# A change to a kernel

A Trainium2 kernel in raw Bass. Each change is traced through the code before it is run; then its result is given, and at the end why.

## The inputs

From the reference program:

~~~python
kernel_name = 'mk_seq_preln_d1_jaxref_r8_dae108'
_drawn_inputs = setup_inputs
def setup_inputs(seed: int=0):
    np.random.seed(seed)
    _w = jnp.asarray
    def _L0_attn_setup():
        import jax, jax.numpy as jnp
        import numpy as np
        HIDDEN = 512
        HEADS = 32
        D_K = HIDDEN // HEADS
        key = jax.random.key(seed)
        ks = jax.random.split(key, 5)
        scale = 1.0 / np.sqrt(HIDDEN)
        x = jax.random.normal(ks[0], (2, 256, HIDDEN), dtype=jnp.float32)
        w_q = jax.random.uniform(ks[1], (HIDDEN, HIDDEN), jnp.float32, -scale, scale)
        w_k = jax.random.uniform(ks[2], (HIDDEN, HIDDEN), jnp.float32, -scale, scale)
        w_v = jax.random.uniform(ks[3], (HIDDEN, HIDDEN), jnp.float32, -scale, scale)
        w_o = jax.random.uniform(ks[4], (HIDDEN, HIDDEN), jnp.float32, -scale, scale)
        return {'x': x, 'w_q': w_q, 'w_k': w_k, 'w_v': w_v, 'w_o': w_o}
    _L0_attn_in = _L0_attn_setup()
    def _L0_ffn_setup():
        import jax, jax.numpy as jnp
        import numpy as np
        H, F, E, K = (512, 800, 8, 2)
        B, S = (1, 64)
        key = jax.random.key(seed)
        k0, k1, k2, k3, k4 = jax.random.split(key, 5)
        x = jax.random.normal(k0, (B, S, H), dtype=jnp.float32)
        gate_w = jax.random.normal(k1, (E, H), dtype=jnp.float32) * 0.02
        w1 = jax.random.normal(k2, (E, F, H), dtype=jnp.float32) * 0.02
        w3 = jax.random.normal(k3, (E, F, H), dtype=jnp.float32) * 0.02
        w2 = jax.random.normal(k4, (E, H, F), dtype=jnp.float32) * 0.02
        return {'x': x, 'gate_w': gate_w, 'w1': w1, 'w2': w2, 'w3': w3}
    _L0_ffn_in = _L0_ffn_setup()
    _d = {'L0_attn_x': _L0_attn_in['x'], 'L0_attn_w_q': _L0_attn_in['w_q'], 'L0_attn_w_k': _L0_attn_in['w_k'], 'L0_attn_w_v': _L0_attn_in['w_v'], 'L0_attn_w_o': _L0_attn_in['w_o'], 'L0_ffn_gate_w': _L0_ffn_in['gate_w'], 'L0_ffn_w1': _L0_ffn_in['w1'], 'L0_ffn_w2': _L0_ffn_in['w2'], 'L0_ffn_w3': _L0_ffn_in['w3']}
    _x0 = _d['L0_attn_x']
    _d['L0_attn_x'] = jax.random.normal(jax.random.fold_in(jax.random.key(seed), 1), (2, 512, 512), dtype=_x0.dtype)
    del _x0
    return _d
def setup_inputs(seed=0):
    import zlib
    import numpy as np
    out = dict(_drawn_inputs(seed))
    spreads = {}
    factors = {'L0_attn_w_q': 5.831,
     'L0_attn_w_k': 4.907,
     'L0_attn_w_v': 3.023,
     'L0_attn_w_o': 3.0,
     'L0_ffn_gate_w': 3.956,
     'L0_ffn_w1': 3.502,
     'L0_ffn_w2': 3.421,
     'L0_ffn_w3': 3.413}
    for name, (base, spread) in spreads.items():
        noise = np.random.default_rng([zlib.crc32(name.encode()), seed]).standard_normal(out[name].shape)
        drawn = base * np.exp(spread * noise) if base else spread * noise
        out[name] = jnp.asarray(drawn.astype(out[name].dtype))
    for name, factor in factors.items():
        out[name] = (out[name] * factor).astype(out[name].dtype)
    return out
~~~

## The kernel

This version passes the check below. Parts that the changes do not touch are left out, as marked.

~~~python
import concourse.bass as bass
from concourse import mybir
from contextlib import ExitStack
P = 128
B, S, HID = 2, 512, 512
NH, D = 32, 16
T = B * S
NT = T // P
TPB = S // P
HC = HID // P
E, F, TOPK = 8, 800, 2
FC = -(-F // P)
# ... lines 13 to 20 left out
BLOCK = 32
RING = 4
SUBS = 3
CAP_0 = 2 * P
CAP = 302
# ... lines 26 to 29 left out
MT = E + EXTRA
THIRDS = sum(c > 2 * P for c in CAPS)
LAST = E - 1
AHEAD = 28
# ... lines 34 to 39 stand in the diff
LOADS = ((0, 2), (2, 4), (4, NU))
W13 = (FC - 1) * UNIT + TUNIT
PARTS = 3
EPS = 1e-5
def moe_layer(nc: bass.Bass, x, wq, wk, wv, wo, gw, w13, w2, w2t, out):
    f32, f32r, bf16 = mybir.dt.float32, mybir.dt.float32r, mybir.dt.bfloat16
    fp16 = mybir.dt.float16
    i32, u32 = mybir.dt.int32, mybir.dt.uint32
    ALU, ACT, AX = mybir.AluOpType, mybir.ActivationFunctionType, mybir.AxisListType
    xn2_dram = nc.dram_tensor("xn2_rows", [1 + T, HID], f32, kind="Internal").ap()
    ctx = ExitStack()
    with ctx:
        def sem(name):
            return ctx.enter_context(nc.semaphore(name))
        def sb(c, name, shape, dt=f32):
            return c.enter_context(nc.sbuf_tensor(name, shape, dt))
        ident = sb(ctx, "ident", [P, P])
# ... lines 57 to 62 left out
        neg_max = sb(ctx, "neg_max", [P, 2, BLOCK], f32r)
        max_rows = sb(ctx, "max_rows", [P, 2, BLOCK], f32r)
# ... lines 65 to 68 left out
        full_at = sb(ctx, "full_at", [P, E, SUBS])
        key_bias = sb(ctx, "key_bias", [P, E])
        cap_bias = sb(ctx, "cap_bias", [P, E])
        row_of = sb(ctx, "row_of", [P, P])
        tokens_0 = sb(ctx, "tokens_0", [P, NT])
        from_row_0 = sb(ctx, "from_row_0", [P, 2], u32)
# ... lines 75 to 80 stand in the diff
        q_lo = sb(proj, "q_lo", [P, NT, S], f32r)
        k_hi = sb(proj, "k_hi", [P, NT, S], f32r)
        k_lo = sb(proj, "k_lo", [P, NT, S], f32r)
# ... lines 84 to 94 left out
        w_hi, w_lo = zip(*((sb(pro, f"w{n}_hi", [P, HC, HID], f32r), sb(pro, f"w{n}_lo", [P, HC, HID], f32r))
# ... lines 96 to 129 left out
        xn2 = sb(ctx, "xn2", [P, NT, HID])
# ... lines 131 to 133 left out
        xg, y_sb = xn2[:, 0:SUBS, :], xn2[:, SUBS:2 * SUBS, :]
        yT = x1[:, :, :].rearrange("p t h -> p (t h)")[:, 0:HC * CAP].rearrange("p (h t) -> p h t", h=HC)
        xgT_hi = sb(ctx, "xgT_hi", [P, HC, CAP], f32r)
        xgT_lo = sb(ctx, "xgT_lo", [P, HC, CAP], f32r)
# ... lines 138 to 142 left out
        second = sb(ctx, "second", [P, NT])
# ... lines 144 to 163 left out
        first = sb(ctx, "first", [P, E])
# ... lines 165 to 181 left out
        weight_of = sb(ctx, "weight_of", [P, TOPK, NT, PARTS, NSUB], bf16)
        w_rest = sb(ctx, "w_rest", [P, 2, TOPK, NT])
        weight_parts = sb(ctx, "weight_parts", [P, PARTS, NSUB])
# ... lines 185 to 194 stand in the diff
        more_i = sb(ctx, "more_i", [P, 1], i32)
        new_f = sb(ctx, "new_f", [P, MT])
        new_i = sb(ctx, "new_i", [P, MT], i32)
        ps4 = ctx.enter_context(nc.psum_tensor("ps4", [P, 4, 512], f32))
        ps2 = ctx.enter_context(nc.psum_tensor("ps2", [P, 2, 512], f32))
        ps_o = ctx.enter_context(nc.psum_tensor("ps_o", [P, 512], f32))
        ps_m = ctx.enter_context(nc.psum_tensor("ps_m", [P, 512], f32))
        banks = [ps4[:, i, :] for i in range(4)] + [ps2[:, i, :] for i in range(2)] + [ps_o[:, :], ps_m[:, :]]
# ... lines 203 to 215 left out
        s_const = sem("s_const")
# ... lines 217 to 239 left out
        s_zero, s_zt = sem("s_zero"), sem("s_zt")
# ... lines 241 to 245 left out
        s_hot, s_inv, s_where = sem("s_hot"), sem("s_inv"), sem("s_where")
# ... lines 247 to 250 left out
        s_w2 = sem("s_w2")
        s_hi13, s_lo13 = sem("s_hi13"), sem("s_lo13")
        s_hi2 = sem("s_hi2")
# ... lines 254 to 259 stand in the diff
        s_down, s_yt, s_yr, s_ye = (sem(n) for n in ("s_down", "s_yt", "s_yr", "s_ye"))
# ... lines 261 to 267 stand in the diff
                jobs += [("t", b, i) for i in range(TPB)]
            jobs += [(kind, b, i) for kind in "qk" for i in range(HC)]
            if b == 0:
# ... lines 271 to 317 left out
        def subs_of(i):
            return -(-cap_of(i) // P)
        def rows_of_sub(i, m):
            return min(P, cap_of(i) - m * P)
        def thirds(i):
            return sum(subs_of(n) == SUBS for n in range(i)) if isinstance(i, int) else THIRDS
        def subs_ahead(i):
            return 2 * i + thirds(i)
        def sub_at(i):
            return SUBS * i if isinstance(i, int) else 2 * (i - E) + MORE_AT
        def by_rows(i):
            return subs_of(i) == 2
        def rows_tiles(i):
            return sum(by_rows(n) for n in range(i)) if isinstance(i, int) else i - THIRDS
        def downs_done(eng, i):
            if not isinstance(i, int) or i and by_rows(i - 1):
                eng.wait_ge(s_last, 2 * rows_tiles(i))
            elif i:
                eng.wait_ge(s_down, HC * thirds(i))
        def y_bank(i, m):
# ... lines 338 to 343 stand in the diff
            return (ps_m[:, :], ps2[:, 0, :], ps2[:, 1, :])[m] if isinstance(i, int) and i == 0 else (
                ps_m[:, :], ps_o[:, :])[m % 2]
        def max_bank(g, what):
# ... lines 347 to 355 left out
        lg_banks = (ps_o[:, :], ps4[:, 2, :], ps4[:, 3, :])
        block = ctx.enter_context(nc.Block())
        @block.sync
        def _(sp):
# ... lines 360 to 365 left out
            sp.dma_start(w_raw[0][:, :, P:HID], wq_c[:, :, P:HID]).then_inc(s_w[0], 16)
# ... lines 367 to 372 left out
            sp.dma_start(xn2_dram[0:1, :], rec_row[0:1, :]).then_inc(s_rows, 16)
# ... lines 374 to 388 left out
            for s in range(-4, NG + 2):
# ... lines 390 to 405 left out
                if 0 <= g < NG:
                    half, c = g % 2, g // 2
# ... lines 408 to 467 left out
            for b in range(B):
                sp.wait_ge(s_xn2, TPB * (b + 1))
                sp.dma_start(xn2_dram[1:1 + T, :].rearrange("(n p) h -> p n h", p=P)[:, b * TPB:(b + 1) * TPB, :],
                             xn2[:, b * TPB:(b + 1) * TPB, :]).then_inc(s_rows, 16)
            for m in range(subs_of(0)):
                sp.wait_ge(s_xg[m], 16)
# ... lines 474 to 482 left out
            for m in range(SUBS):
                sp.wait_ge(s_add[m], 16 * landed(E, m))
        @block.gpsimd
        def _(pool):
            pool.memset(idle_b[:, :], 1.0).then_inc(s_idle, 1)
            pool.memset(ident[:, :], 0.0).then_inc(s_zero, 1)
# ... lines 489 to 492 left out
            pool.affine_select(out=ident[:, :], in_=ident[:, :], compare_op=ALU.not_equal, fill=1.0,
                               base=0, pattern=[[-1, P]], channel_multiplier=1).then_inc(s_const, 1)
            pool.affine_select(out=before_b[:, :], in_=before_b[:, :], compare_op=ALU.is_gt, fill=0.0,
                               base=0, pattern=[[1, P]], channel_multiplier=-1).then_inc(s_const, 1)
            pool.memset(ones_b[:, :], 1.0).then_inc(s_const, 1)
            pool.wait_ge(s_xn, TPB)
            pool.memset(v_ones[:, :, :, :, 1], 1.0).then_inc(s_const, 1)
# ... lines 500 to 502 left out
            pool.iota(e_of[:, :, :], pattern=[[0, NT], [1, E]], base=0, channel_multiplier=0,
                      allow_small_or_imprecise_dtypes=True).then_inc(s_const, 1)
            pool.iota(tile_of[:, :, :], pattern=[[1, E], [0, E]], base=0, channel_multiplier=0,
                      allow_small_or_imprecise_dtypes=True).then_inc(s_const, 1)
            pool.iota(row_of[:, :], pattern=[[1, P]], base=0, channel_multiplier=0,
                      allow_small_or_imprecise_dtypes=True).then_inc(s_const, 1)
            pool.iota(sub_of[:, :], pattern=[[1, NSUB]], base=0, channel_multiplier=0,
                      allow_small_or_imprecise_dtypes=True).then_inc(s_const, 1)
            pool.iota(full_at[:, :, :], pattern=[[0, E], [CAP_MORE, SUBS]], base=0, channel_multiplier=0,
                      allow_small_or_imprecise_dtypes=True).then_inc(s_const, 1)
            pool.iota(key_bias[:, 1:E], pattern=[[-1, E - 1]], base=E - 1, channel_multiplier=0,
                      allow_small_or_imprecise_dtypes=True).then_inc(s_const, 1)
            pool.memset(key_bias[:, 0:1], float(2 * E * T)).then_inc(s_const, 1)
            pool.memset(cap_bias[:, 1:E], float(CAP + STEP)).then_inc(s_const, 1)
            pool.memset(cap_bias[:, 0:1], float(CAP_0)).then_inc(s_const, 1)
            pool.iota(token_parts[:, 0, :, :], pattern=[[0, TOPK], [P, NT]], base=0, channel_multiplier=0,
                      allow_small_or_imprecise_dtypes=True).then_inc(s_const, 1)
            pool.iota(token_parts[:, 1, :, :], pattern=[[0, TOPK], [0, NT]], base=1, channel_multiplier=1,
                      allow_small_or_imprecise_dtypes=True).then_inc(s_const, 1)
            pool.iota(dump_1[:, 0:SUBS * LAST].rearrange("p (t m) -> p t m", m=SUBS), pattern=[[0, LAST], [P, SUBS]],
                      base=T + 1, channel_multiplier=1, allow_small_or_imprecise_dtypes=True).then_inc(s_const, 1)
# ... lines 524 to 531 stand in the diff
            prepare(1)
            pool.wait_ge(s_job, n_of["k", 1, HC - 1] + 1)
            prepare(2)
            pool.wait_ge(s_job, len(jobs))
            prepare(3)
            for c in range(NG // 2 - 1):
# ... lines 538 to 544 left out
                pool.tensor_tensor(o_lo[:, c, :], o_all[:, c, :], o_hi[:, c, :].bitcast(f32),
                                   ALU.subtract).then_inc(s_ol, 1)
                if c == 4:
# ... lines 548 to 550 left out
                    for n in range(HC):
                        pool.wait_ge(s_woh, n + 1)
                        pool.tensor_tensor(wo_lo[:, n, :], wo_sb[:, n, :], wo_hi[:, n, :].bitcast(f32),
                                           ALU.subtract).then_inc(s_wol, 1)
            pool.wait_ge(s_pv, 2 * TPB * NG)
            pool.memset(w2_sb[:, FC - 1, :], 0.0).then_inc(s_tail, 1)
            def gather(at, i):
                for m in range(subs_of(i)):
                    rows = rows_of_sub(i, m)
                    pool.indirect_dma_start(
                        out=xg[0:rows, m, :], out_offset=None, in_=xn2_dram[:, :],
                        in_offset=bass.IndirectOffsetOnAxis(ap=at[0:rows, m:m + 1], axis=0)).then_inc(s_xg[m], 16)
            def rows_in(i, count):
# ... lines 564 to 571 stand in the diff
                pool.wait_ge(s_now, count)
                for m in range(n):
                    rows = rows_of_sub(i, m)
                    pool.wait_ge(s_ye, subs_ahead(i) + m + 1)
                    pool.tensor_tensor(carrier[:, m:m + 1], dump_1[:, 0:1], dump_1[:, 0:1], ALU.add)
                    pool.indirect_dma_start(
                        out=out[:, :], out_offset=bass.IndirectOffsetOnAxis(ap=to_now[0:rows, m:m + 1], axis=0),
                        in_=y_sb[0:rows, m, :], in_offset=None, compute_op=ALU.add).then_inc(s_add[m], 16)
            def added(i):
                for m in range(SUBS):
                    count = landed(i, m)
                    if not (isinstance(count, int) and count == 0):
                        pool.wait_ge(s_add[m], 16 * count)
# ... lines 585 to 609 stand in the diff
            def three(o, x_hi, x_lo, w_hi, w_lo, start, stop):
                pe.matmul(o, x_hi, w_hi, start=start, stop=False)
                pe.matmul(o, x_hi, w_lo, start=False, stop=False)
# ... lines 613 to 635 left out
            def scores(g, u):
# ... lines 637 to 641 left out
                kc, half = divmod(u, 2)
# ... lines 643 to 678 left out
            for n, (kind, b, i) in enumerate(jobs[:-1]):
# ... lines 680 to 693 left out
                else:
                    which = "qkv".index(kind)
                    at = slice(i * P, (i + 1) * P)
                    opening = kind == "q" and (b, i) in ((0, 0), (0, 1), (1, 0))
# ... lines 698 to 771 left out
            def turned(t):
# ... lines 773 to 834 left out
            for t in range(NT):
                last = pe.matmul(ps2[:, 0, 0:E], ones_b[:, :], pk[:, t * E:(t + 1) * E],
# ... lines 837 to 845 left out
            def slots():
                for k in range(TOPK):
                    pe.wait_ge(s_hot, k + 1)
                    for t in range(NT):
# ... lines 850 to 855 stand in the diff
                    for t in range(NT):
                        last = pe.matmul(ps_m[:, 0:PARTS * NSUB], row_hot[:, k, t, :],
# ... lines 858 to 873 stand in the diff
                                                       (w13_hi, xgT_lo, s_xl, s_xl_0)):
                    pe.wait_ge(ready, 1)
                    pe.wait_ge(ready_0, 1)
                    for c in range(HC):
                        if c == HC // 2:
                            pe.wait_ge(ready, subs_of(0))
                        last = pe.matmul(ps4[:, 0, 0:cap], w_part[:, c * P:(c + 1) * P], x_part[:, c, 0:cap],
                                         start=(w_part is w13_hi and x_part is xgT_hi and c == 0),
                                         stop=(x_part is xgT_lo and c == HC - 1))
                return last
            def up(i):
                cap = cap_of(i)
                first = isinstance(i, int) and i == 0
                second = isinstance(i, int) and i == 1
                if not first:
                    pe.wait_ge(s_xl, subs_ahead(i) + subs_of(i))
# ... lines 890 to 895 stand in the diff
                        rows_out(i - 1)
                    pe.wait_ge(s_lo13, NU * i + u + 1)
                    if u == 0 and not first:
# ... lines 899 to 902 left out
                    if u < NU - 1:
                        for half, done in ((0, s_ug), (1, s_up)):
                            if u >= 2:
                                pe.wait_ge((s_silu, s_act)[half], NU * i + u - 1)
                            if first and u == half == 0:
                                last = first_products(cap)
                            for c in range(HC if not first or u or half else 0):
# ... lines 910 to 922 left out
            def rows_out(i):
                pe.wait_ge(s_yt, HC * (thirds(i) + 1))
                for m in range(subs_of(i)):
                    rows = rows_of_sub(i, m)
# ... lines 927 to 930 left out
            def down(i, h):
                first = isinstance(i, int) and i == 0
                if h >= 2:
                    pe.wait_ge(s_yt, HC * thirds(i) + h - 1)
                elif not first:
                    pe.wait_ge(s_ye, subs_ahead(i - 1) + min(h + 2, subs_of(i - 1)))
                cap = cap_of(i)
                for c in range(FC - 1):
                    if h == 0 and c in (0, FC // 2):
                        pe.wait_ge(s_lo2[c // (FC // 2)], i + 1)
# ... lines 941 to 945 left out
                    if h == 1 and c == FC - 3:
# ... lines 947 to 951 left out
            def down_tail(i, h, cap):
                pe.matmul(ps2[:, h % 2, 0:cap], w2_hi[0:STACK, FC - 1, h * P:(h + 1) * P], act_hi[0:STACK, FC - 1, 0:cap],
                          start=False, stop=True).then_inc(s_down, 1)
            def down_rows(i, m):
                n = rows_of_sub(i, m)
                rows = slice(m * P, m * P + n)
                for c in range(FC - 1):
                    if m == 0 and c in (0, FC // 2):
# ... lines 960 to 966 stand in the diff
            def down_rows_tail(i, m):
                n = rows_of_sub(i, m)
                if m == 0:
                    pe.wait_ge(s_al, NU * (i + 1))
                    pe.wait_ge(s_lo2[2], i + 1)
                pe.matmul(y_bank(i, m)[0:n, :], act_hi[0:STACK, FC - 1, m * P:m * P + n], w2_hi[0:STACK, FC - 1, :],
# ... lines 973 to 979 stand in the diff
                    if follows:
                        rows_in(i + 1, 0)
                    down_rows(i, 0)
                    if follows:
                        rows_in(i + 1, 1)
                    down_rows_tail(i, 0)
                    down_rows(i, 1)
# ... lines 987 to 994 stand in the diff
            keep_warm(ps4[:, 1, :], 4)
# ... lines 996 to 1003 stand in the diff
                step(i)
            n = tiles_taken(pe)
            with pe.Fori(E, MT) as i:
                with pe.If(i < n):
                    for m in range(2):
                        rows_in(i, m)
                    step(i)
        @block.scalar
        def _(a):
# ... lines 1013 to 1015 left out
            def weights(which):
                a.wait_ge(s_w[which], 16)
                at = slice(P if which == 0 else 0, HID)
                a.activation(w_hi[which][:, :, at], w_raw[which][:, :, at], ACT.Copy).then_inc(s_wh, 1)
# ... lines 1020 to 1022 left out
            a.activation(w_hi[0][:, :, 0:P], w_raw[0][:, :, 0:P], ACT.Copy).then_inc(s_wqh, 1)
            for n, (kind, b, i) in enumerate(jobs[:-1]):
# ... lines 1025 to 1031 left out
                if kind == "t":
                    a.activation(xnT_hi[:, :, i * P:(i + 1) * P], o.rearrange("p (c t) -> p c t", c=HC),
                                 ACT.Copy).then_inc(s_ja, 1)
                elif kind == "v":
                    a.activation(v_ones[:, b * TPB + i, :, :, 0], o.rearrange("p (h d) -> p h d", d=D),
                                 ACT.Copy).then_inc(s_ja, 1)
                else:
                    hi = q_hi if kind == "q" else k_hi
                    a.activation(hi[:, b * HC + i, :], o, ACT.Copy).then_inc(s_ja, 1)
            def raw_out(g, q0, q1):
# ... lines 1042 to 1045 left out
                a.activation(o_raw[:, g % 2, q0:q1], ps_o[:, q0:q1],
                             ACT.Copy).then_inc(s_or, 2 if q1 - q0 == S else 1)
            whole = [b for at, b in steps if at is None]
            for b in range(TPB * (NG + 1)):
# ... lines 1050 to 1052 left out
                if (s, p) == (0, 1):
                    a.wait_ge(s_job, len(jobs))
                    a.activation(v_ones[:, NT - 1, :, :, 0], ps_o.rearrange("p (h d) -> p h d", d=D),
                                 ACT.Copy).then_inc(s_ja, 1)
                for u in (2 * p, 2 * p + 1):
                    if s < NG:
                        n = s * UNITS + u
                        kc, half = divmod(u, 2)
# ... lines 1061 to 1068 left out
            def turned(t):
# ... lines 1070 to 1075 left out
            def split13(i, u):
                first = isinstance(i, int) and i == 0
# ... lines 1078 to 1083 left out
                else:
                    a.activation(tail_w[:, :, 0, :], w13_sb[:, at].rearrange("p (c n) -> p c n", c=HC),
                                 ACT.Copy).then_inc(s_hi13, 1)
            root(B + 2, 0, 2)
            a.wait_ge(s_on, NG // 2)
            a.activation(o_hi[:, NG // 2 - 1, :], o_all[:, NG // 2 - 1, :], ACT.Copy).then_inc(s_endh, 1)
# ... lines 1090 to 1107 left out
            def split2(i, h):
# ... lines 1109 to 1111 left out
                a.activation(w2_hi[:, c, :], w2_sb[:, c, :], ACT.Copy).then_inc(s_hi2, 1)
            def silu(i, u, cap):
                first = isinstance(i, int) and i == 0
# ... lines 1115 to 1123 left out
                if tail:
                    a.activation(tail_lo[:, 0:cap], ps4[2 * FTAIL:P, 2 * (u % 2), 0:cap], ACT.Copy).then_inc(s_tail_lo, 1)
# ... lines 1126 to 1130 left out
            def inner_hi(i, u, cap):
                a.wait_ge(s_act, NU * i + u + 1)
                downs_done(a, i)
                if u < NU - 1:
                    a.activation(act_hi[:, u, 0:cap], act[:, u % 2, 0:cap], ACT.Copy).then_inc(s_ah, 1)
                else:
                    at = slice(FTAIL, 2 * FTAIL)
# ... lines 1138 to 1150 stand in the diff
                    a.wait_ge(s_init, 16 * (SUBS + 1))
                else:
                    a.wait_ge(s_yr, SUBS * thirds(i))
                cap = cap_of(i)
                a.activation(yT[:, h, 0:cap], ps2[:, h % 2, 0:cap], ACT.Copy).then_inc(s_yt, 1)
            def y_out(i, m):
                if by_rows(i):
                    a.wait_ge(s_last, 2 * rows_tiles(i) + m + 1)
                else:
                    a.wait_ge(s_yr, SUBS * thirds(i) + m + 1)
                a.wait_ge(s_weight, 1)
                free = landed(i, m)
                if not (isinstance(free, int) and free == 0):
                    a.wait_ge(s_add[m], 16 * free)
                rows = rows_of_sub(i, m)
                a.activation(y_sb[0:rows, m, :], y_bank(i, m)[0:rows, :], ACT.Copy,
                             scale=inv[0:rows, 1, bass.ds(sub_at(i) + m, 1)]).then_inc(s_ye, 1)
            def step(i):
                cap = cap_of(i)
                follows = isinstance(i, int) and i < LAST
# ... lines 1171 to 1199 left out
            a.activation(second[:, :], gap[:, :], ACT.Exp).then_inc(s_lex, 1)
            rows_hi(0, 0)
            for half, (ready, done) in enumerate(((s_xt_0, s_xh_0), (s_xt, s_xh))):
                a.wait_ge(ready, half + 1)
                a.activation(xgT_hi[:, 2 * half:2 * half + 2, P:2 * P],
                             ps2[:, half, 0:2 * P].rearrange("p (c t) -> p c t", c=2), ACT.Copy).then_inc(done, 1)
# ... lines 1206 to 1216 left out
        def _(v):
            chain, norms = [0], [0]
            def link(ins):
                chain[0] += 1
                ins.then_inc(s_dve, 1)
                v.wait_ge(s_dve, chain[0])
            def spread(x, t0, t1):
                for t in range(t0, t1):
                    ins = v.bn_stats(stats[:, t, :], x[:, t, :])
                link(ins)
            def variance(t0, t1):
                for t in range(t0, t1):
                    ins = v.bn_aggr(aggr[:, t, :], stats[:, t, :])
                link(ins)
                v.tensor_scalar(rstd[:, t0:t1], aggr[:, t0:t1, 1], EPS, None, ALU.add).then_inc(s_var, 1)
            def scaled(to, x, t0, t1, done):
# ... lines 1233 to 1235 left out
                for t in range(t0, t1):
                    v.tensor_scalar(to[:, t, :], x[:, t, :], aggr[:, t, 0:1], rstd[:, t:t + 1],
                                    ALU.subtract, ALU.mult).then_inc(done, 1)
            def weights(which):
                v.wait_ge(s_wh, which + 1)
                at = slice(P if which == 0 else 0, HID)
                v.tensor_tensor(w_lo[which][:, :, at], w_raw[which][:, :, at], w_hi[which][:, :, at].bitcast(f32),
                                ALU.subtract).then_inc(s_wl, 1)
# ... lines 1244 to 1248 left out
            def maxima_turned(g):
                v.wait_ge(s_mx, 16 * (g + 1))
                if g == 0:
                    v.wait_ge(s_pad, 1)
# ... lines 1253 to 1258 stand in the diff
                if t % 2:
                    link(ins)
                    variance(t - 1, t + 1)
# ... lines 1262 to 1264 left out
            v.tensor_tensor(w_lo[0][:, :, 0:P], w_raw[0][:, :, 0:P], w_hi[0][:, :, 0:P].bitcast(f32),
                            ALU.subtract).then_inc(s_wql, 1)
            for n, (kind, b, i) in enumerate(jobs[:-1]):
# ... lines 1268 to 1275 left out
                if kind == "t":
                    v.wait_ge(s_ja, a_count[n])
                    at = slice(i * P, (i + 1) * P)
                    v.tensor_tensor(xnT_lo[:, :, at], job_bank[n].rearrange("p (c t) -> p c t", c=HC),
                                    xnT_hi[:, :, at].bitcast(f32), ALU.subtract).then_inc(s_jd, 1)
                elif kind in "qk":
                    hi, lo = (q_hi, q_lo) if kind == "q" else (k_hi, k_lo)
                    v.wait_ge(s_ja, a_count[n])
                    v.tensor_tensor(lo[:, b * HC + i, :], job_bank[n], hi[:, b * HC + i, :].bitcast(f32),
                                    ALU.subtract).then_inc(s_jd, 1)
# ... lines 1286 to 1290 left out
            def residual(t):
# ... lines 1292 to 1294 left out
                v.tensor_tensor(x1[:, t, :], o, x1[:, t, :], ALU.add).then_inc(s_res, 1)
# ... lines 1296 to 1360 left out
            for n, (bank, tiles) in enumerate(((0, range(TPB)), (2, range(NT - 1, NT)), (1, range(TPB, NT - 1)))):
                v.wait_ge(s_lg, n + 1)
                lg = lg_banks[bank][:, 0:NT * E].rearrange("p (t e) -> p t e", e=E)
                for t in tiles:
                    ins = v.max(top[:, t, :], lg[:, t, :])
                link(ins)
                for t in tiles:
                    ins = v.max_index(top_i[:, t, :], top[:, t, :], lg[:, t, :])
            link(ins)
            link(v.tensor_copy(top_f[:, :, :], top_i[:, :, :]))
            for k in range(TOPK):
                ins = v.tensor_tensor(pick[:, k, :, :], e_of[:, :, :], wide(top_f[:, :, k]), ALU.is_equal)
# ... lines 1373 to 1412 left out
            for k in range(TOPK):
                ins = v.tensor_tensor(slot_p[:, k, :, :], pick[:, k, :, :], slot_e[:, :, :], ALU.mult)
# ... lines 1415 to 1420 left out
            def experts_of_tiles():
# ... lines 1422 to 1431 left out
                v.tensor_scalar(new_i[:, :], new_f[:, :], 0.0, None, ALU.not_equal).then_inc(s_slot, 1)
            def subs_hot():
                subs = sub_of[:, :].unsqueeze(1).broadcast_to([P, NT, NSUB])
                for k in range(TOPK):
                    ins = v.tensor_tensor(sub_hot[:, k, :, :], subs,
# ... lines 1437 to 1444 left out
            def tables():
                v.wait_ge(s_inv, 1)
                v.tensor_copy(from_row[:, :], ps2[:, 0, 0:NSUB]).then_inc(s_where, 1)
                link(v.tensor_copy(inv[:, 0, :], ps2[:, 0, 0:NSUB]))
                link(v.scalar_tensor_tensor(empty[:, :], inv[:, 0, :], 0.0, dump_1[:, :], ALU.is_equal, ALU.mult))
                v.scalar_tensor_tensor(to_row[:, :], inv[:, 0, :], -1.0, empty[:, :],
                                       ALU.add, ALU.add).then_inc(s_where, 1)
# ... lines 1452 to 1461 left out
            def weights_of(k):
                for n in range(PARTS):
                    ins = v.tensor_tensor(weight_of[:, k, :, n, :], sub_hot[:, k, :, :],
                                          parts[:, n, k, :].unsqueeze(2).broadcast_to([P, NT, NSUB]), ALU.mult)
                ins.then_inc(s_heavy, 1)
            def weights_in():
# ... lines 1468 to 1470 left out
                v.tensor_tensor(inv[:, 1, :], inv[:, 1, :], weight_parts[:, 2, :], ALU.add).then_inc(s_weight, 1)
            def split2(i, h):
                v.wait_ge(s_hi2, 2 * i + h + 1)
                downs_done(v, i)
                c = slice(FC // 2, FC - 1) if h else slice(0, FC // 2)
                v.tensor_tensor(w2_lo[:, c, :], w2_sb[:, c, :], w2_hi[:, c, :].bitcast(f32),
                                ALU.subtract).then_inc(s_lo2[h], 1)
                if h:
                    at = slice(FTAIL, 2 * FTAIL)
                    v.tensor_tensor(w2_hi[at, FC - 1, :], w2_sb[at, FC - 1, :], w2_hi[at, FC - 1, :].bitcast(f32),
                                    ALU.subtract).then_inc(s_lo2[2], 1)
            def rows_lo(i, m):
                v.wait_ge(s_xh, subs_ahead(i) + m + 1)
                if not (isinstance(i, int) and i == 0):
# ... lines 1485 to 1492 stand in the diff
                    v.tensor_tensor(tail_sum[:, 0:cap], ps4[0:2 * FTAIL, 2 * (u % 2), 0:cap], tail_lo[:, 0:cap],
                                    ALU.add).then_inc(s_tail_sum, 1)
                v.wait_ge(s_silu, NU * i + u + 1)
# ... lines 1496 to 1498 left out
                elif not (isinstance(i, int) and i == 0):
# ... lines 1500 to 1504 left out
                else:
                    at = slice(FTAIL, 2 * FTAIL)
                    v.tensor_tensor(act[at, u % 2, 0:cap], gate[at, u % 2, 0:cap], tail_sum[at, 0:cap],
                                    ALU.mult).then_inc(s_act, 1)
            def inner_lo(i, u, cap):
                v.wait_ge(s_ah, NU * i + u + 1)
                downs_done(v, i)
                if u < NU - 1:
                    v.tensor_tensor(act_lo[:, u, 0:cap], act[:, u % 2, 0:cap], act_hi[:, u, 0:cap].bitcast(f32),
                                    ALU.subtract).then_inc(s_al, 1)
                else:
                    at = slice(FTAIL, 2 * FTAIL)
                    v.tensor_tensor(act_hi[2 * FTAIL:STACK, u, 0:cap], act[at, u % 2, 0:cap], act_hi[at, u, 0:cap].bitcast(f32),
                                    ALU.subtract).then_inc(s_al, 1)
            def step(i):
                opening, second = (isinstance(i, int) and i == n for n in range(2))
                cap = cap_of(i)
                for u in range(NU):
# ... lines 1523 to 1525 left out
                    if opening and u <= NU - 3:
                        split13(0, u + 2)
                    if opening and u == 0:
                        rows_of(1)
# ... lines 1530 to 1535 stand in the diff
                    if second and u == 1:
                        weights_of(1)
                    if second and u == 2:
                        weights_in()
                    if u in (3, 4):
# ... lines 1541 to 1547 stand in the diff
                            rows_lo(i + 1, m)
                        for u in (((0, 1), (2, 3), (4, 5, 6)) if i else ((0, 1), (2,), (3, 4, 5, 6)))[m]:
                            split13(i + 1, u)
            v.wait_ge(s_sent, 1)
            subs_hot()
            rows_lo(0, 0)
            for half, (ready, done) in enumerate(((s_xh_0, s_xl_0), (s_xh, s_xl))):
                v.wait_ge(ready, half + 1)
                at = xgT_lo[:, 2 * half:2 * half + 2, P:2 * P]
                v.tensor_tensor(at, ps2[:, half, 0:2 * P].rearrange("p (c t) -> p c t", c=2),
                                xgT_hi[:, 2 * half:2 * half + 2, P:2 * P].bitcast(f32), ALU.subtract).then_inc(done, 1)
# ... lines 1559 to 1572 left out
def kernel(L0_attn_x, L0_attn_w_q, L0_attn_w_k, L0_attn_w_v, L0_attn_w_o,
# ... lines 1574 to 1577 left out
    def rows_first(w_t):
        r, n = w_t.shape
        return np.ascontiguousarray(w_t.reshape(r // P, P, n).transpose(1, 0, 2).reshape(P, -1))
    order = np.array([(8 * c + 4 * half + 2 * p + par) * D + d for c in range(HC)
# ... lines 1582 to 1588 stand in the diff
    w2_t = w2.transpose(0, 2, 1)
    w2_main = np.ascontiguousarray(
        w2_t[:, :main, :].reshape(E, FC - 1, P, HID).transpose(0, 2, 1, 3).reshape(E, P, -1))
    arrays = {
        "x": np.asarray(L0_attn_x).reshape(T, HID),
# ... lines 1594 to 1608 left out
~~~

## The check

Each version is built for the chip and then run in the instruction-level simulator with its race detector on. The run must end, and the outputs must be finite and agree with the reference within bounds. A version can fail by a data race, a semaphore race, a deadlock, NaN or inf, wrong values, a read of memory that it has not written, or a refusal by the build. The simulator fills memory that was never written with NaN and refuses most reads of bytes that still belong to an earlier tile. The race detector takes semaphore waits and drains, with what follows from them, as order. Queue order serves between TensorE's matmuls and transposes, except in the row-tile case below; on another engine it does not order a compute instruction's write after an earlier compute instruction's read, whatever the distance. It also counts as data races, when nothing orders them, two engines on one PSUM bank and 32-partition quadrant, reads included; two matmuls from different row tiles of one tiling mode into one bank and quadrant; and two Pool instructions in which different Q7 cores both read or both write the same 16 partitions, the cores being counted from each operand's start partition. A wait on an engine's compute instruction covers its earlier compute instructions. Most reads of SBUF or PSUM bytes last written under another tensor's name are refused, padding included.

## Change 1, to the kernel above

~~~diff
--- before.py
+++ after.py
@@ -34,6 +34,8 @@
 FILL = {57: (0, 0, 2), 58: (0, 2, 3), 59: (0, 3, 4), 60: (1, 0, 1), 61: (1, 1, 2), 62: (1, 2, 3), 63: (1, 3, 4)}
 MORE_AT = SUBS * LAST + 2
 NSUB = MORE_AT + 2 * EXTRA
+PIECED = 2
+PIECED_AT = SUBS * PIECED
 UNIT = 2 * HC * P
 TUNIT = 2 * HC * FTAIL
 NU = FC
@@ -75,6 +77,8 @@
         token_parts = sb(ctx, "token_parts", [P, 2, TOPK, NT])
         dump_1 = sb(ctx, "dump_1", [P, NSUB])
         gw_pad = sb(ctx, "gw_pad", [P, HC, 32])
+        spread_4 = sb(ctx, "spread_4", [P, P // BLOCK, P // BLOCK, BLOCK])
+        piece_of = sb(ctx, "piece_of", [P, 1])
         chunk_sum = sb(ctx, "chunk_sum", [P, E])
         proj = ExitStack()
         q_hi = sb(proj, "q_hi", [P, NT, S], f32r)
@@ -185,10 +189,11 @@
         inv = sb(ctx, "inv", [P, 2, NSUB])
         empty = sb(ctx, "empty", [P, NSUB])
         from_row = sb(ctx, "from_row", [P, NSUB], u32)
+        from_piece = sb(ctx, "from_piece", [P, P // BLOCK, MORE_AT - PIECED_AT], u32)
         to_row = sb(ctx, "to_row", [P, NSUB], u32)
         from_now = sb(ctx, "from_now", [P, SUBS], u32)
         to_now = sb(ctx, "to_now", [P, SUBS], u32)
-        carrier = sb(ctx, "carrier", [P, SUBS + 1])
+        carrier = sb(ctx, "carrier", [P, SUBS + E])
         passed = sb(ctx, "passed", [P, E, E])
         tile_f = sb(ctx, "tile_f", [P, MT])
         tile_i = sb(ctx, "tile_i", [P, MT], i32)
@@ -254,6 +259,8 @@
         s_lo2 = [sem(f"s_lo2_{h}") for h in range(3)]
         s_xg = [sem(f"s_xg{m}") for m in range(SUBS)]
         s_xt, s_xh, s_xl = (sem(n) for n in ("s_xt", "s_xh", "s_xl"))
+        s_piece = [sem(f"s_piece{m}") for m in range(SUBS)]
+        s_list, s_from, s_xd = sem("s_list"), sem("s_from"), sem("s_xd")
         s_ug, s_up, s_silu, s_act = (sem(n) for n in ("s_ug", "s_up", "s_silu", "s_act"))
         s_ah, s_al = (sem(n) for n in ("s_ah", "s_al"))
         s_tail_lo, s_tail_sum = sem("s_tail_lo"), sem("s_tail_sum")
@@ -261,7 +268,7 @@
         s_last = sem("s_last")
         s_add = [sem(f"s_add{m}") for m in range(SUBS)]
         s_now, s_sent = sem("s_now"), sem("s_sent")
-        N_CONST = 18
+        N_CONST = 19 + P // BLOCK
         jobs = []
         for b in range(B):
             if b == 0:
@@ -338,6 +345,28 @@
             return ps2[:, m, :] if by_rows(i) else (ps_o[:, :], ps2[:, 0, :], ps2[:, 1, :])[m]
         def landed(i, m):
             return i if m < 2 else thirds(i)
+        def pieced(i):
+            return isinstance(i, int) and i >= PIECED
+        def blocks_of(i, m):
+            return -(-rows_of_sub(i, m) // BLOCK)
+        def pieces_ahead(i, m):
+            return sum(blocks_of(n, m) for n in range(PIECED, i) if m < subs_of(n))
+        def subs_pieced(i):
+            return subs_ahead(i) - subs_ahead(PIECED)
+        def subs_turned(i):
+            return subs_ahead(i) if isinstance(i, int) else subs_ahead(i) - subs_pieced(E)
+        def whole_rows(i, m):
+            return landed(i, m) if isinstance(i, int) else i - (E - PIECED)
+        def turned_home(i, m):
+            n = blocks_of(i, m) * P
+            home = xn2[:, 2 * SUBS + m, 0:n] if m < 2 else xg[:, m, HID - n:HID]
+            return home.rearrange("p (c t) -> p c t", c=HC)
+        def turned_rows(i, m):
+            if pieced(i):
+                turned = turned_home(i, m)
+            else:
+                turned = rows_bank(i, m).rearrange("p (c t) -> p c t", c=HC)
+            return turned[:, :, 0:rows_of_sub(i, m)]
         def unit_at(u):
             return u * UNIT, UNIT if u < NU - 1 else TUNIT
         def rows_bank(i, m):
@@ -524,8 +553,12 @@
             pool.iota(dump_1[:, SUBS * LAST:NSUB].rearrange("p (t m) -> p t m", m=2), pattern=[[0, EXTRA + 1], [P, 2]],
                       base=T + 1, channel_multiplier=1, allow_small_or_imprecise_dtypes=True).then_inc(s_const, 1)
             pool.memset(gw_pad[:, :, :], 0.0).then_inc(s_gz, 1)
+            pool.memset(spread_4[:, :, :, :], 0.0).then_inc(s_zt, 1)
             pool.memset(e_before[:, :, :], 1.0).then_inc(s_zt, 1)
-            pool.wait_ge(s_zt, 1)
+            pool.wait_ge(s_zt, 2)
+            pool.affine_select(out=spread_4[:, :, :, :], in_=spread_4[:, :, :, :], compare_op=ALU.not_equal,
+                               fill=float(P // BLOCK), base=0, pattern=[[-BLOCK, P // BLOCK], [0, P // BLOCK], [-1, BLOCK]],
+                               channel_multiplier=1).then_inc(s_const, 1)
             pool.affine_select(out=e_before[:, :, :], in_=e_before[:, :, :], compare_op=ALU.is_gt, fill=0.0,
                                base=0, pattern=[[1, E], [-1, E]], channel_multiplier=0).then_inc(s_const, 1)
             pool.wait_ge(s_job, n_of["q", 1, HC - 1] + 1)
@@ -564,8 +597,17 @@
                 n = subs_of(i)
                 pool.tensor_copy(from_now[:, 0:n], from_row[:, bass.ds(sub_at(i), n)]).then_inc(s_now, 1)
                 pool.wait_ge(s_now, count)
-                pool.tensor_tensor(carrier[:, SUBS:], dump_1[:, 0:1], dump_1[:, 0:1], ALU.add)
+                pool.tensor_tensor(carrier[:, SUBS:SUBS + 1], dump_1[:, 0:1], dump_1[:, 0:1], ALU.add)
                 gather(from_now, i)
+            def pieces_in(i):
+                pool.tensor_tensor(carrier[:, SUBS + i:SUBS + i + 1], dump_1[:, 0:1], dump_1[:, 0:1], ALU.add)
+                for m in range(subs_of(i)):
+                    for g in range(blocks_of(i, m)):
+                        at = sub_at(i) + m - PIECED_AT
+                        pool.indirect_dma_start(
+                            out=xg[:, m, g * P:(g + 1) * P], out_offset=None,
+                            in_=xn2_dram[:, :].rearrange("r (a k) -> (r a) k", a=P // BLOCK),
+                            in_offset=bass.IndirectOffsetOnAxis(ap=from_piece[:, g, at:at + 1], axis=0)).then_inc(s_piece[m], 16)
             def add_rows(i, count):
                 n = subs_of(i)
                 pool.tensor_copy(to_now[:, 0:n], to_row[:, bass.ds(sub_at(i), n)]).then_inc(s_now, 1)
@@ -585,25 +627,29 @@
             pool.wait_ge(s_where, 1)
             pool.wait_ge(s_rows, 16 * (1 + B))
             gather(from_row_0, 0)
-            pool.tensor_tensor(carrier[:, SUBS:], dump_1[:, 0:1], dump_1[:, 0:1], ALU.add).then_inc(s_sent, 1)
+            pool.tensor_tensor(carrier[:, SUBS:SUBS + 1], dump_1[:, 0:1], dump_1[:, 0:1], ALU.add).then_inc(s_sent, 1)
             pool.wait_ge(s_where, 2)
             pool.wait_ge(s_xt, subs_ahead(1))
             rows_in(1, 1)
             for i in range(E):
                 if i < E - 2:
-                    pool.wait_ge(s_xt, subs_ahead(i + 2))
-                    rows_in(i + 2, 2 * i + 2)
+                    if i == 0:
+                        pool.wait_ge(s_from, 1)
+                        pool.wait_ge(s_xt, subs_ahead(2))
+                    else:
+                        pool.wait_ge(s_xd, subs_pieced(i + 2))
+                    pieces_in(i + 2)
                 if i == 0:
                     pool.wait_ge(s_where, 3)
                     pool.wait_ge(s_init, 16 * (SUBS + 1))
                 added(i)
-                add_rows(i, 2 * i + 3 if i < E - 2 else E + i)
+                add_rows(i, i + 2)
             n = tiles_taken(pool)
             with pool.Fori(E, MT) as i:
                 with pool.If(i < n):
-                    rows_in(i, 2 * i)
+                    rows_in(i, 2 * i - (E - 2))
                     added(i)
-                    add_rows(i, 2 * i + 1)
+                    add_rows(i, 2 * i - (E - 3))
                     added(i + 1)
         @block.tensor
         def _(pe):
@@ -850,6 +896,13 @@
                         last = pe.matmul(ps2[:, 0, 0:NSUB], row_hot[:, k, t, :], token_of[:, k, t, :],
                                          start=(k == 0 and t == 0), stop=(k == TOPK - 1 and t == NT - 1))
                 last.then_inc(s_inv, 1)
+            def pieces_listed():
+                pe.wait_ge(s_where, 3)
+                n = MORE_AT - PIECED_AT
+                for g in range(P // BLOCK):
+                    last = pe.matmul(ps_o[:, g * n:(g + 1) * n], spread_4[:, g, :, :].rearrange("p a j -> p (a j)"),
+                                     inv[:, 0, PIECED_AT:MORE_AT], start=True, stop=True)
+                last.then_inc(s_list, 1)
             def slot_weights():
                 for k in range(TOPK):
                     pe.wait_ge(s_heavy, k + 1)
@@ -858,16 +911,19 @@
                                          weight_of[:, k, t, :, :].rearrange("p a m -> p (a m)"),
                                          start=(k == 0 and t == 0), stop=(k == TOPK - 1 and t == NT - 1))
                 last.then_inc(s_invw, 1)
+            def chunk_in(m, rows, c):
+                return xg[0:rows, m, :].rearrange("r (p c) -> r c p", c=HC)[:, c, :]
             def rows_in(i, m):
                 rows = rows_of_sub(i, m)
-                pe.wait_ge(s_xg[m], 16 * (landed(i, m) + 1))
+                pe.wait_ge(s_xg[m], 16 * (whole_rows(i, m) + 1))
+                if isinstance(i, int) and i == m == 1:
+                    pe.wait_ge(s_from, 1)
                 if not isinstance(i, int):
                     pe.wait_ge(s_ye, subs_ahead(i))
                 if not (isinstance(i, int) and i == 0):
                     pe.wait_ge(s_xl, subs_ahead(i) + max(m - 1, 0))
                 for c in range(HC):
-                    last = pe.transpose(rows_bank(i, m)[:, c * P:c * P + rows], xg[0:rows, m, c * P:(c + 1) * P],
-                                        ident[0:rows, 0:rows])
+                    last = pe.transpose(rows_bank(i, m)[:, c * P:c * P + rows], chunk_in(m, rows, c), ident[0:rows, 0:rows])
                 last.then_inc(s_xt, 1)
             def first_products(cap):
                 for w_part, x_part, ready, ready_0 in ((w13_hi, xgT_hi, s_xh, s_xh_0), (w13_lo, xgT_hi, s_xh, s_xh_0),
@@ -890,6 +946,8 @@
                 for u in range(NU):
                     if u == 2 and first:
                         slots()
+                    if u == 4 and first:
+                        pieces_listed()
                     if u == 3 and second:
                         slot_weights()
                     if u == 1 and isinstance(i, int) and not first and not by_rows(i - 1):
@@ -960,7 +1018,7 @@
                         pe.wait_ge(s_lo2[c // (FC // 2)], i + 1)
                     if m == 0:
                         pe.wait_ge(s_al, NU * i + c + 1)
-                    if m == 1 and c == FC // 2 and isinstance(i, int) and i < LAST and subs_of(i + 1) == SUBS:
+                    if m == 1 and c == FC // 2 and isinstance(i, int) and i == 0:
                         rows_in(i + 1, 2)
                     three(y_bank(i, m)[0:n, :], act_hi[:, c, rows], act_lo[:, c, rows], w2_hi[:, c, :],
                           w2_lo[:, c, :], c == 0, False)
@@ -973,7 +1031,7 @@
                           start=False, stop=True).then_inc(s_last, 1)
             def step(i):
                 up(i)
-                follows = isinstance(i, int) and i < LAST
+                follows = isinstance(i, int) and i + 1 < PIECED
                 if by_rows(i):
                     if not (isinstance(i, int) and i == 0):
                         pe.wait_ge(s_ye, subs_ahead(i))
@@ -987,8 +1045,6 @@
                     down_rows_tail(i, 1)
                 else:
                     for h in range(HC):
-                        if h < subs_of(i + 1):
-                            rows_in(i + 1, h)
                         down(i, h)
             pe.wait_ge(s_sorted, 1)
             rows_in(0, 0)
@@ -996,8 +1052,7 @@
             pe.wait_ge(s_xg[1], 16)
             for half, done in enumerate((s_xt_0, s_xt)):
                 for c in range(2):
-                    at = slice((2 * half + c) * P, (2 * half + c + 1) * P)
-                    last = pe.transpose(ps2[:, half, c * P:(c + 1) * P], xg[:, 1, at], ident[:, :])
+                    last = pe.transpose(ps2[:, half, c * P:(c + 1) * P], chunk_in(1, P, 2 * half + c), ident[:, :])
                 last.then_inc(done, 1)
             keep_warm(ps4[:, 1, :], 6)
             for i in range(E):
@@ -1138,13 +1193,14 @@
                     a.activation(act_hi[0:FTAIL, u, 0:cap], act[at, u % 2, 0:cap], ACT.Copy)
                     a.activation(act_hi[at, u, 0:cap], act[at, u % 2, 0:cap], ACT.Copy).then_inc(s_ah, 1)
             def rows_hi(i, m):
-                a.wait_ge(s_xt, subs_ahead(i) + m + 1)
+                if pieced(i):
+                    a.wait_ge(s_xd, subs_pieced(i) + m + 1)
+                else:
+                    a.wait_ge(s_xt, subs_turned(i) + m + 1)
                 if not (isinstance(i, int) and i == 0):
                     a.wait_ge(s_up, NU * i)
                 rows = rows_of_sub(i, m)
-                a.activation(xgT_hi[:, :, m * P:m * P + rows],
-                             rows_bank(i, m).rearrange("p (c t) -> p c t", c=HC)[:, :, 0:rows],
-                             ACT.Copy).then_inc(s_xh, 1)
+                a.activation(xgT_hi[:, :, m * P:m * P + rows], turned_rows(i, m), ACT.Copy).then_inc(s_xh, 1)
             def hidden_out(i, h):
                 a.wait_ge(s_down, HC * thirds(i) + h + 1)
                 if thirds(i) == 0:
@@ -1253,6 +1309,8 @@
                 if g >= 2:
                     v.wait_ge(s_row[(g - 2) % 4], 64 * ((g - 2) // 4 + 1))
                 v.transpose(max_rows[:, g % 2, :].bitcast(f32), neg_max[:, g % 2, :].bitcast(f32)).then_inc(s_mt, 1)
+            for a in range(P // BLOCK):
+                v.memset(piece_of[BLOCK * a:BLOCK * (a + 1), :], float(a)).then_inc(s_const, 1)
             for t, done in enumerate((s_x[0], *s_x_more)):
                 v.wait_ge(done, 16)
                 ins = v.bn_stats(stats[:, t, :], x_sb[:, t, :])
@@ -1485,8 +1543,18 @@
                     v.wait_ge(s_up, NU * i)
                 rows = rows_of_sub(i, m)
                 at = slice(m * P, m * P + rows)
-                v.tensor_tensor(xgT_lo[:, :, at], rows_bank(i, m).rearrange("p (c t) -> p c t", c=HC)[:, :, 0:rows],
-                                xgT_hi[:, :, at].bitcast(f32), ALU.subtract).then_inc(s_xl, 1)
+                v.tensor_tensor(xgT_lo[:, :, at], turned_rows(i, m), xgT_hi[:, :, at].bitcast(f32),
+                                ALU.subtract).then_inc(s_xl, 1)
+            def pieces_from():
+                v.wait_ge(s_list, 1)
+                n = MORE_AT - PIECED_AT
+                v.tensor_scalar(from_piece[:, :, :], ps_o[:, 0:P // BLOCK * n].rearrange("p (g n) -> p g n", n=n),
+                                piece_of[:, 0:1], None, ALU.add).then_inc(s_from, 1)
+            def pieces_turned(i, m):
+                n = blocks_of(i, m)
+                v.wait_ge(s_piece[m], 16 * (pieces_ahead(i, m) + n))
+                v.transpose(turned_home(i, m).rearrange("p c (g k) -> p g c k", k=BLOCK),
+                            xg[:, m, 0:n * P].rearrange("p (g k c) -> p g c k", k=BLOCK, c=HC)).then_inc(s_xd, 1)
             def gated(i, u, cap):
                 if u == NU - 1:
                     v.wait_ge(s_tail_lo, i + 1)
@@ -1530,6 +1598,8 @@
                     if opening and u == 1:
                         tables()
                         experts_of_tiles()
+                    if opening and u == NU - 2:
+                        pieces_from()
                     if second and u == 0:
                         token_weights()
                         weights_of(0)
@@ -1541,7 +1611,14 @@
                         split2(i, u - 3)
                     if u == NU - 2:
                         inner_lo(i, u, cap)
+                    if isinstance(i, int) and 2 <= i < LAST and u in (1, 2):
+                        for m in ((0, 2), (1,))[u - 1]:
+                            if m < subs_of(i + 1):
+                                pieces_turned(i + 1, m)
                 inner_lo(i, NU - 1, cap)
+                if second:
+                    for m in range(subs_of(2)):
+                        pieces_turned(2, m)
                 if isinstance(i, int) and i < LAST:
                     for m in range(SUBS):
                         if m < subs_of(i + 1):
@@ -1582,7 +1659,7 @@
                       for par in range(2) for d in range(D) for half in range(2) for p in range(2)])
     w1, w2, w3 = (np.asarray(w) for w in (L0_ffn_w1, L0_ffn_w2, L0_ffn_w3))
     main = (FC - 1) * P
-    gate_w, up_w = (w.transpose(0, 2, 1).reshape(E, HC, P, F).transpose(0, 2, 1, 3) for w in (w1, w3))
+    gate_w, up_w = (w.transpose(0, 2, 1).reshape(E, P, HC, F) for w in (w1, w3))
     pairs = np.stack([w[..., :main].reshape(E, P, HC, FC - 1, P).transpose(0, 1, 3, 2, 4) for w in (gate_w, up_w)], axis=3)
     tails = np.concatenate([w[..., main:] for w in (gate_w, up_w)], axis=3)
     w13 = np.ascontiguousarray(np.concatenate([pairs.reshape(E, P, -1), tails.reshape(E, P, -1)], axis=2))
~~~

### Trace

1. Hunks in order.
- `PIECED = 2`, `PIECED_AT = 6`.
- New SBUF `spread_4` (2048 B per partition), `piece_of` and `from_piece` (4·17·4 = 272 B); `carrier` grows to 11 columns.
- New semaphores `s_piece[3]`, `s_list`, `s_from`, `s_xd`; `N_CONST` goes from 18 to 23.
- New helpers; `turned_home` uses xn2 rows 6, 7 and the end of xg row 2.
- Pool builds `spread_4`. `pieces_in` replaces the whole-row gathers of experts 2..7, and the `s_now` counts change.
- PE: `pieces_listed` in ps_o, strided `chunk_in`, no `rows_in` for experts 2..7.
- ACT and DVE take `turned_rows`; DVE gains `piece_of` memsets, `pieces_from` and `pieces_turned`.
- Host: w13's hidden dimension becomes (P, HC).

2. Are the values right? `spread_4` holds 4 where partition = 32g + j, for each a. So `pieces_listed` gives output partition 32a + j the value 4·inv[32g + j], and `piece_of` adds a. The largest index is 4·1024 + 3 = 4099 against 4100 piece rows, so it is in bounds. Piece a then holds hidden 128a..128a+127 of token 32g + j. `pieces_turned` reads "p (g k c)" and turns 32×32 blocks, so out[32a + k, c, 32g + j] is hidden 128a + 4k + c = 4p + c. The host's `reshape(E, P, HC, F)` also puts hidden 4p + c at (p, c), and `chunk_in` takes column 4p + c for experts 0, 1 and the extra tiles. All three agree.

3. Padding and shape: a 34-row third sub has two blocks, so pieces fill xg[:,2,0:256] and the home is xg[:,2,256:512], disjoint. For m < 2 with four blocks the homes are xn2 rows 6 and 7 of 8, outside xg (0..2) and y_sb (3..5). Block rows past the cap are gathered from real DRAM rows by a valid index, and `[:, :, 0:rows]` drops them. All bytes carry xn2's own name.

4. Constants. Pool's printed `s_const` increments: 4 through `v_ones`, four iotas to `sub_of` (8), `full_at` 9, `key_bias` 10 and 11, `cap_bias` 12 and 13, `token_parts` 14 and 15, `dump_1` 16 and 17, `e_before` 18. New: `spread_4` and four DVE memsets, 23 = 19 + 4. The wait `s_zt` 2 covers both memsets. Can a wait be met by the wrong increment? DVE now increments beside Pool, so a wait below 23, such as one for `ident` alone, would be ambiguous. Every line that waits on `s_const` is left out. A wait at `N_CONST` is sound; a smaller one cannot be judged here, so this stays open.

5. `pieces_listed` at u == 4 of `up(0)` waits `s_where` 3. DVE's `tables()` runs at its u == 1 and needs `s_inv`, which PE posts at u == 2 in `slots()`. PE's u == 3 needs `s_act` at 2, that is gated 0 and 1, which precede `tables`. No cycle. The bank is ps_o, while tile 0's row banks are ps_m and ps2. Its next printed write is `rows_in(1, 1)`, which now waits `s_from` 1, incremented by the DVE instruction that reads ps_o. `pieces_from` takes one PSUM input and an SBUF pointer scalar. The DVE `link` waits between the early memsets and this read cover `piece_of`.

6. Pool's first trip: `s_from` 1 and `s_xt` ≥ `subs_ahead(2)`. With expert 1 at three subs that is 5: two from tile 0 and three from `rows_in(1, 0..2)`. So tile 1's reads of xg are over before `pieces_in(2)` overwrites it. A middle trip, i = 2: `s_xd` ≥ `subs_pieced(4)`, so all pieces of expert 3 are turned before those of 4 land. The last, i = 5, does this for expert 7. `at` ends at 21 + 1 − 6 = 16 of 17 columns. Carrier columns 5..10 fit in 11.

7. Piece counts: `16 * (pieces_ahead(i, m) + n)` is the full total so far. The next expert's pieces start only after `s_xd` for this one, so no later DMA can fill the count. The DMA page warns of partial fills on a shared semaphore; here all DMAs in flight on one semaphore belong to the awaited group, which closes it.

8. DVE turns expert i+1 in the order m = 0, 2, 1, yet `rows_hi` waits `subs_pieced(i) + m + 1`. Could `rows_hi(i+1, 1)` start after subs 0 and 2 only? It also waits `s_up` ≥ NU·(i+1). PE's u = 5 of tile i waits `s_act` ≥ NU·i + 4, which is `gated(i, 3)`, behind u == 2's turn of m = 1 on DVE. That second wait closes it.

9. Reuse of the home: `pieces_turned(i+1, m)` overwrites what `rows_hi(i, m)` and `rows_lo(i, m)` read. `rows_lo` waits `s_xh`, so ACT's read is covered. DVE's own read needs more than queue order: `up(i)` waits `s_xl` for all subs, and DVE's gating in step(i) waits `s_silu`, which follows those products. The turn stands at u == 1, after that. Expert 2 is turned at the end of step(1), with no earlier turned tile in the homes; the xn2 store of rows 6, 7 is covered through Pool's `s_rows` wait and `s_piece`.

10. Cycles between Pool and DVE: step(2) u == 1 needs `pieces_in(3)`, issued after `add_rows(0)` and before `add_rows(1)`, and needing `s_xd` from the end of step(1). Step(3) needs `pieces_in(4)`, behind `add_rows(1)`, that is `y_out(1)`, whose inputs come in `up(2)`. Each dependency points backward.

11. Extra tiles. `s_now`: 1 from `rows_in(1)`, then 2..9 from eight `add_rows`. At i = 8 the loop waits 2·8 − 6 = 10 and 2·8 − 5 = 11; at 9, 12 and 13. `whole_rows(8)` = 2, so `s_xg` waits 48: tiles 0, 1 and this one. `subs_turned(8)` returns to 5, matching `s_xt`. The gather into xg follows `add_rows(7)`, whose `s_ye` wait lies behind expert 7's turning.

12. Removed PE `rows_in` calls took `s_xl` waits along; `up(i)` still waits `s_xl` itself, and ps_m gains no new writer. The hard-coded `i == 0` for `rows_in(1, 2)` needs expert 1 to have three subs; the `CAPS` lines are left out, though CAP = 302 fits.

13. Weighing. Indices, counts, layouts and reuse close. The one weak place is the second engine on `s_const`, which would be a semaphore race if an unseen wait is partial. The riskiest new access otherwise is the out-of-order turn into the homes, closed by `a.wait_ge(s_up, NU * i)`. The forecast is that the version will pass, with the unseen `s_const` waits as the main doubt.

Verdict before the run: it passes the check (chance of passing: 62 in 100).

### Result

The version failed with a semaphore race.

~~~text
SemaphoreRace: PE (I-1612) waits for semaphore $126 s_const >= 1, which can be met by DVE (I-7659) (incremented it to 1) and also by Pool (I-1054) (incremented it to 5), Pool (I-1057) (incremented it to 6), Pool (I-1058) (incremented it to 7): on hardware the wait may pass after either.
~~~

## Trying a fix

Step 4 names this fault: PE's `s_const` wait for 1 can be met by DVE's first `piece_of` memset (to 1), or by Pool's increments to 5, 6 and 7. Pool must be the only incrementer. DVE alone reads `piece_of`, and the printed `link(ins)` already orders that.

~~~diff
--- before.py
+++ after.py
@@ -269,5 +269,5 @@
         s_add = [sem(f"s_add{m}") for m in range(SUBS)]
         s_now, s_sent = sem("s_now"), sem("s_sent")
-        N_CONST = 19 + P // BLOCK
+        N_CONST = 19
         jobs = []
         for b in range(B):
@@ -1311,5 +1311,5 @@
                 v.transpose(max_rows[:, g % 2, :].bitcast(f32), neg_max[:, g % 2, :].bitcast(f32)).then_inc(s_mt, 1)
             for a in range(P // BLOCK):
-                v.memset(piece_of[BLOCK * a:BLOCK * (a + 1), :], float(a)).then_inc(s_const, 1)
+                v.memset(piece_of[BLOCK * a:BLOCK * (a + 1), :], float(a))
             for t, done in enumerate((s_x[0], *s_x_more)):
                 v.wait_ge(done, 16)
~~~

Pool alone now raises `s_const`, to 18 old increments plus one for `spread_4`, so `N_CONST` is 19 and no wait starves. The memsets precede the linked `bn_stats`, whose wait covers them before `pieces_from` reads `piece_of`. The change adds no space or semaphore. What remains is a second fault that the early stop hid, most likely in the new turned homes, the `ps_o` use or the piece gathers. Chance of passing: 72 in 100.

The patched version passed the check.

The pass confirms that `s_const` with Pool as sole printed producer and `N_CONST = 19` satisfies the check; it was not run on a chip. The patch cures the fault and gives up no part of the change and no overlap. The two hunks were tested only together. The second fault that the forecast feared did not appear. No other printed place shows the slip: both `s_zt` increments are Pool's.

## Why change 1 failed

With increments of 1, as here, a wait for at least a count proves one engine's work only if another engine's increments that it does not count are ordered after the wait, or after the increments it counted. Before the change, Pool's program order gave each count of `s_const` one meaning. On a chip the engines meet only through semaphores, so PE may pass early, before Pool's constant is ready; the version was not run there.

The trace in hindsight. Step 4 saw the fault and let it go: "DVE now increments beside Pool, so a wait below 23, such as one for `ident` alone, would be ambiguous", then "this stays open". Step 13 kept it only as a doubt and forecast a pass. "A smaller one cannot be judged here" gave up too early: no printed line orders the DVE memsets after Pool's early increments, so a smaller wait that either engine's increment can meet would race, and only whether one exists was open. Step 4's "a wait below 23" is also wider than the message bears out: it lists Pool's increments only to 5, 6 and 7, the three before `pool.wait_ge(s_xn, TPB)`. Pool's later increments follow that wait, which is likely met by DVE work after the memsets, so only waits for 1 to 6 would then be ambiguous.

Printed code made one likely. Pool increments `s_const` for `ident` early and only later reaches `pool.wait_ge(s_xn, TPB)` and the iotas, while the "t" jobs, which likely use `ident`, stand first in the job list. A wait there for all 23 would hold that work behind Pool's whole constant list. The waiting line is left out, and only the message gives its threshold, 1; Pool's increments were in the printed code and DVE's in the diff.

The recount of 18 and 23 in step 4 holds, and so does step 5's claim that DVE's `link` waits cover `piece_of`, on which the patched version relies.

To carry over. When a change makes a second engine increment a semaphore that one engine alone had counted, treat every wait below the full total as ambiguous unless other waits order the increments, and look for consumers that need an early item such as an identity before the rest is ready.
